# A change to a kernel

A Trainium2 kernel in raw Bass. Each change is traced through the code before it is run; then its result is given, and at the end why.

## The inputs

The reference program's inputs, by name, type and shape:

~~~text
x: float32 [3125, 256]
src: int32 [50000]
dst: int32 [50000]
L0_gnn_weight: float32 [256, 256]
L0_gnn_attn_l: float32 [4, 64]
L0_gnn_attn_r: float32 [4, 64]
L0_ffn_attention_mask: float32 [8, 1, 1, 128]
L0_ffn_wr: float32 [256, 1]
L0_ffn_br: float32 [1]
L0_ffn_w1: float32 [256, 1024]
L0_ffn_b1: float32 [1024]
L0_ffn_w2: float32 [1024, 256]
L0_ffn_b2: float32 [256]
L1_gnn_W: float32 [256, 256]
L1_gnn_b: float32 [256]
L1_ffn_W_fx: float32 [256, 512]
L1_ffn_b_fx: float32 [512]
L1_ffn_W_x: float32 [256, 512]
L1_ffn_b_x: float32 [512]
L1_ffn_W_slice: float32 [64, 64]
L1_ffn_b_slice: float32 [64]
L1_ffn_W_q: float32 [64, 64]
L1_ffn_W_k: float32 [64, 64]
L1_ffn_W_v: float32 [64, 64]
L1_ffn_W_out: float32 [512, 256]
L1_ffn_b_out: float32 [256]
L1_ffn_temperature: float32 [1, 8, 1, 1]
L2_gnn_W: float32 [256, 256]
L2_gnn_b: float32 [256]
L2_ffn_router_w: float32 [8, 256]
L2_ffn_w1: float32 [8, 256, 256]
L2_ffn_b1: float32 [8, 256]
L2_ffn_w2: float32 [8, 256, 256]
L2_ffn_b2: float32 [8, 256]
L3_gnn_W: float32 [256, 8, 32]
L3_gnn_att_src: float32 [8, 32]
L3_gnn_att_dst: float32 [8, 32]
L3_gnn_bias: float32 [256]
L3_ffn_Wr: float32 [256, 8]
L3_ffn_br: float32 [8]
L3_ffn_W1: float32 [8, 256, 512]
L3_ffn_b1: float32 [8, 512]
L3_ffn_W2: float32 [8, 512, 256]
L3_ffn_b2: float32 [8, 256]
L3_ffn_gamma: float32 [256]
L3_ffn_beta: float32 [256]
~~~

## The kernel

This version passes the check below. Parts that the changes do not touch are left out, as marked.

~~~python
import concourse.bass as bass
from concourse import mybir
from contextlib import ExitStack
F32 = mybir.dt.float32
I32 = mybir.dt.int32
BF16 = mybir.dt.bfloat16
ALU = mybir.AluOpType
ACT = mybir.ActivationFunctionType
AX = mybir.AxisListType
ds = bass.ds
P = 128
D = 256
KB = D // P
N_NODES = 3125
N_EDGES = 50000
NT = (N_NODES + P - 1) // P
REST = N_NODES - (NT - 1) * P
CH = 5
NC = NT // CH
CW = CH * P
HALF = CW // 2
ROW = 264
ET = 392
SLOTS = 416
# ... lines 25 to 31 stand in the diff
ORDER = ("g0", "f0", "g1", "t1", "g2", "m2", "g3", "f3", "n3")
GNNS = ("g0", "g1", "g2", "g3")
BIG_NUM = 3.0e38
# ... lines 35 to 40 stand in the diff
    def __init__(self, sem):
        self.sem, self.done, self.turn = sem, 0, 0
    def mark(self, ins):
        ins.then_inc(self.sem, 1)
        self.done += 1
    def sync(self, eng):
        eng.wait_ge(self.sem, self.turn + self.done)
    def step(self, eng, ins):
        self.mark(ins)
        self.sync(eng)
# ... lines 51 to 55 left out
def build(nc, a, out):
    ctx = ExitStack()
    with ctx:
        def sb(name, shape, dt=F32):
            return ctx.enter_context(nc.sbuf_tensor(name, shape, dt))
        sems = {}
        def sem(name):
            if name not in sems:
                sems[name] = ctx.enter_context(nc.semaphore(name))
            return sems[name]
        X = sb("X", [P, NT * D])
        ACC = sb("ACC", [P, NT * ROW])
        BIG = sb("BIG", [P, 12800])
        XS = sb("XS", [P, CH * D])
# ... lines 70 to 72 left out
        WG = sb("WG", [P, KB * 272])
        SW = sb("SW", [P, CH * 512])
# ... lines 75 to 82 stand in the diff
        IOTAB = sb("IOTAB", [P, P], BF16)
        ZEROB = sb("ZEROB", [P, NT], BF16)
# ... lines 85 to 95 left out
        DINV = sb("DINV", [P, NT])
        DEG = sb("DEG", [P, NT])
        SMALL = sb("SMALL", [P, 6 * 200])
        IDN = sb("IDN", [P, 2 * NT], I32)
        SLI = sb("SLI", [P, 4], I32)
        SLF = sb("SLF", [P, 16])
        TMP = sb("TMP", [P, 2 * ROW])
        COEF = sb("COEF", [P, NT])
        CSTB = sb("CSTB", [P, 13 * D])
        B1 = sb("B1", [P, 16])
        PB = [ctx.enter_context(nc.psum_tensor(f"PB{i}", [P, 512], F32)) for i in range(8)]
# ... lines 107 to 112 stand in the diff
        dst2 = SW[:, 0:ET].bitcast(I32)
        dlo = SW[:, ET:2 * ET].bitcast(I32)
        dhi = SW[:, 2 * ET:3 * ET].bitcast(I32)
        dlob = SW[:, 3 * ET:3 * ET + ET // 2].bitcast(BF16)
        dhib = SW[:, 4 * ET:4 * ET + ET // 2].bitcast(BF16)
        HB = 7
        H_TURNS = ET // (2 * HB)
        H_EARLY = 8
        ob = OH[:, 0:HB * P].bitcast(BF16)
        oa = TMP[:, 0:HB * NT].bitcast(BF16)
        slot_src = SW[:, 0:512].bitcast(I32)
        slot_dst = SW[:, 512:1024].bitcast(I32)
        slot_srcf = SW[:, 1024:1536]
        slot_dstf = SW[:, 1536:2048]
# ... lines 127 to 137 left out
        BOUTB = CSTB[:, 11 * D:12 * D]
        LBIAS = CSTB[:, 9 * D:11 * D]
        SWT = BIG[:, :]
        VW, MO, MM = ACC[0:64, 0:2048], ACC[0:64, 2048:3072], ACC[:, 4096:5120]
        TOKT = XS[:, 0:1024]
        WSUM = SMALL[:, 200:712]
        NORM, RN, RNB, KT, VT = SW[0:1, 0:512], SW[0:1, 512:1024], SW[0:64, 512:1024], SW[0:64, 1024:1536], SW[0:64, 1536:2048]
        TOK, QT, ATT, ATTT = XT[0:64, 0:512], XT[0:64, 512:1024], SW[0:64, 0:512], SW[0:64, 2048:2560]
        ROUTER = CSTB[:, 12 * D:12 * D + 16]
        B2D = ACC[0:8 * CH, 0:CH * D]
        COMBW = SMALL[:, 960:960 + P]
        COMB = COMBW[:, 0:8 * CH]
# ... lines 150 to 156 stand in the diff
        def chunks(eng, body):
            with eng.Fori(0, NC - 1) as c:
                body(c, True)
            body(NC - 1, False)
# ... lines 161 to 163 left out
            return (c + 1, j + k - CH) if more else None
        block = ctx.enter_context(nc.Block())
# ... lines 166 to 178 stand in the diff
            sp.dma_start(CSTB[:, D:2 * D], a["L0_gnn_attn_r"].rearrange("h d -> (h d)").partition_broadcast(P)).then_inc(sem("ld_w0"), 16)
            def store_table(st):
                for c in range(NC):
                    sp.wait_ge(sem("rows"), rows_before(st) + AHEAD + (c + 1) * CH)
                    sp.dma_start(table[c * CW:(c + 1) * CW, :].rearrange("(t p) c -> p t c", p=P),
                                 ACC[:, c * CH * ROW:(c + 1) * CH * ROW].rearrange("p (t c) -> p t c", c=ROW)).then_inc(sem("table_stored"), 16)
                    sp.wait_ge(sem("table_stored"), (GNNS.index(st) * NC + c + 1) * 16)
# ... lines 186 to 190 left out
            sp.dma_start(CSTB[:, 2 * D:3 * D], a["L0_ffn_b2"].partition_broadcast(P)).then_inc(sem("ld_f0"), 16)
            sp.dma_start(CSTB[:, 3 * D:4 * D], a["L0_ffn_wr"].rearrange("a b -> (a b)").partition_broadcast(P)).then_inc(sem("ld_f0"), 16)
            sp.dma_start(SLF[:, 15:16], a["L0_ffn_br"].partition_broadcast(P)).then_inc(sem("ld_f0"), 16)
# ... lines 194 to 196 left out
            sp.dma_start(RANKROW, wtab.rearrange("a b -> (a b)").partition_broadcast(P)).then_inc(sem("f0_rankrow"), 16)
# ... lines 198 to 204 stand in the diff
            sp.dma_start(WA[0:64, 2048:4096].rearrange("p (h c) -> p h c", h=8), a["L1_ffn_W_xT"].rearrange("(h p) c -> p h c", p=64)).then_inc(sem("ld_t1"), 16)
# ... lines 206 to 210 left out
            sp.dma_start(BOUTB, a["L1_ffn_b_out"].partition_broadcast(P)).then_inc(sem("ld_t1"), 16)
            sp.dma_start(BFX, a["L1_ffn_b_fx"].rearrange("(a n) -> a n", a=1)).then_inc(sem("ld_t1"), 16)
            sp.dma_start(TEMPC, a["L1_ffn_temperature"].rearrange("a h b c -> (a h b c)").partition_broadcast(P)).then_inc(sem("ld_t1"), 16)
            sp.dma_start(BSL, a["L1_ffn_b_slice"].partition_broadcast(P)).then_inc(sem("ld_t1"), 16)
# ... lines 215 to 221 stand in the diff
            sp.dma_start(WB[:, :].rearrange("p (e b c) -> p e b c", e=8, b=KB), a["L2_ffn_w2"].rearrange("e (b p) c -> p e b c", p=P)).then_inc(sem("ld_m2"), 16)
# ... lines 223 to 225 left out
            sp.wait_ge(sem("m2_b2zero"), 1)
# ... lines 227 to 235 stand in the diff
            sp.wait_ge(sem("f3_chosen"), 1)
            e = [sp.value_load(CHOSEN[0:1, k:k + 1], min_val=0, max_val=7) for k in range(2)]
            one = lambda name, k: a[name][ds(e[k], 1)]
# ... lines 239 to 243 left out
            for k in range(2):
                sp.dma_start(WB[:, k * 1024:(k + 1) * 1024].rearrange("p (b c) -> p b c", b=4),
                             one("L3_ffn_W2", k).rearrange("e (b p) c -> p (e b) c", p=P)).then_inc(sem("ld_f3b"), 16)
                sp.dma_start(CSTB[:, k * D:(k + 1) * D], one("L3_ffn_b2", k).rearrange("e c -> (e c)").partition_broadcast(P)).then_inc(sem("ld_f3b"), 16)
# ... lines 248 to 252 left out
            sp.dma_start(out[(NT - 1) * P:N_NODES, :], X[0:REST, (NT - 1) * D:NT * D]).then_inc(sem("stored"), 16)
            sp.wait_ge(sem("stored"), (NC + 1) * 16)
        @block.gpsimd
        def _(g):
# ... lines 257 to 266 left out
            g.wait_ge(sem("table_stored"), 16 * NC)
            g.wait_ge(sem("ld_idn"), 32)
            for t in range(NT):
                g.indirect_dma_start(out=BIG[:, t * ROW:(t + 1) * ROW], out_offset=None, in_=table,
                                     in_offset=bass.IndirectOffsetOnAxis(ap=IDN[:, t:t + 1], axis=0)).then_inc(sem("g0_gathered"), 16)
                g.indirect_dma_start(out=ACC[:, t * ROW:(t + 1) * ROW], out_offset=None, in_=table,
                                     in_offset=bass.IndirectOffsetOnAxis(ap=IDN[:, NT + t:NT + t + 1], axis=0)).then_inc(sem("g0_gathered"), 16)
            g.wait_ge(sem("slot_tile"), 1)
            for k in range(4):
                g.indirect_dma_start(out=slot_src[:, k * P:(k + 1) * P], out_offset=None, in_=a["src"].rearrange("(t e) -> t e", e=P),
                                     in_offset=bass.IndirectOffsetOnAxis(ap=SLI[:, k:k + 1], axis=0)).then_inc(sem("ld_slots"), 16)
                g.indirect_dma_start(out=slot_dst[:, k * P:(k + 1) * P], out_offset=None, in_=a["dst"].rearrange("(t e) -> t e", e=P),
                                     in_offset=bass.IndirectOffsetOnAxis(ap=SLI[:, k:k + 1], axis=0)).then_inc(sem("ld_slots"), 16)
            def gather_slots(tb, st):
                g.wait_ge(sem("table_stored"), (GNNS.index(tb) + 1) * NC * 16)
                g.wait_ge(sem("slots_ready"), 1)
                g.tensor_copy(IDX[:, 0:GRP], SRCI[:, 0:GRP]).then_inc(sem(f"{st}_ix"), 1)
                with g.Fori(0, TURNS) as i:
                    for q in range(NG):
                        n = i * BODY + q * GRP
                        r = (q + 1) % NG
                        g.wait_ge(sem(f"{st}_mm"), BODY + n - 2 * GRP)
                        g.wait_ge(sem(f"{st}_ix"), i * NG + q + 1)
                        g.tensor_copy(IDX[:, r * GRP:(r + 1) * GRP], SRCI[:, ds(n + GRP, GRP)]).then_inc(sem(f"{st}_ix"), 1)
                        for k in range(q * GRP, (q + 1) * GRP):
# ... lines 292 to 298 stand in the diff
                for j in range(CH):
                    n = c * CH + j
# ... lines 301 to 307 stand in the diff
                                     in_offset=bass.IndirectOffsetOnAxis(ap=IDX[:, k:k + 1], axis=0)).then_inc(sem("a3_in0"), 16)
            with g.Fori(0, NC) as c:
                g.wait_ge(sem("a3_out"), c + 1)
                acc = ACC[:, ds(c * CH * ROW, CH * ROW)].rearrange("p (t c) -> p t c", c=ROW)[:, :, 0:D]
                g.tensor_tensor(acc, acc, CSTB[:, 6 * D:7 * D].unsqueeze(1).to_broadcast([P, CH, D]), ALU.add).then_inc(sem("a3_biased"), 1)
        @block.tensor
        def _(pe):
            pe.sem_inc(sem("tp"), AHEAD)
            pe.wait_ge(sem("cst"), 6)
            def turn(st, c, j):
# ... lines 318 to 320 left out
                for b in range(KB):
                    mm = pe.transpose(PB[j % 2][:, b * P:(b + 1) * P], XS[:, j * D + b * P:j * D + (b + 1) * P], IDENT[:, :])
                mm.then_inc(sem("tp"), 1)
            def project(st, width):
                pe.sem_inc(sem(f"{st}_mm"), AHEAD)
                def body(c, more):
                    for j in range(CH):
                        at = ahead(c, j, 2, more)
                        if at:
                            turn(st, *at)
                        n = c * CH + j
                        pe.wait_ge(sem("xt"), tiles_before(st) + AHEAD + n + 1)
                        pe.wait_ge(sem("rows"), rows_before(st) + AHEAD + n + 1 - CH)
                        for b in range(KB):
                            mm = pe.matmul(PB[2 + j][:, 0:width], XT[:, b * CW + j * P:b * CW + (j + 1) * P],
                                           WG[:, b * GW:b * GW + width], start=(b == 0), stop=(b == KB - 1))
                        mm.then_inc(sem(f"{st}_mm"), 1)
# ... lines 338 to 354 left out
            project("g0", ROW)
# ... lines 356 to 360 left out
            for k in range(4):
# ... lines 362 to 367 stand in the diff
                def body(c, more):
                    pe.wait_ge(sem("xt"), tiles_before(st) + AHEAD + c * CH + CH)
                    pe.wait_ge(*ready1)
                    for h in range(8):
                        n = c * 8 + h
                        pe.wait_ge(sem(f"{st}_act"), AHEAD + n + 1 - 2)
                        for s in range(2):
                            for b in range(KB):
                                mm = pe.matmul(PB[2 + 2 * (h % 2) + s][:, 0:HALF], w1[:, b * 1024 + h * P:b * 1024 + (h + 1) * P],
                                               XT[:, b * CW + s * HALF:b * CW + (s + 1) * HALF], start=(b == 0), stop=(b == KB - 1))
                        mm.then_inc(sem(f"{st}_hid"), 1)
                    if more:
                        for j in range(CH):
                            turn(st, c + 1, j)
                    pe.wait_ge(sem(f"{st}_act"), AHEAD + c * 8 + 8)
                    pe.wait_ge(*ready2)
                    for j in range(CH):
                        n = c * CH + j
                        pe.wait_ge(sem(f"{st}_out"), AHEAD + n + 1 - (1 if j == 0 else 2))
                        for h in range(8):
                            mm = pe.matmul(PB[6 + j % 2][:, 0:D], HT[:, h * CW + j * P:h * CW + (j + 1) * P], w2[:, h * D:(h + 1) * D],
                                           start=(h == 0), stop=(h == 7))
                        mm.then_inc(sem(f"{st}_y"), 1)
                for j in range(CH):
                    turn(st, 0, j)
                chunks(pe, body)
            pe.wait_ge(sem("f0_score"), 1)
            pe.transpose(PB[2][0:NT, 0:P], COEF[:, :], IDENT[:, :]).then_inc(sem("f0_scoreP"), 1)
            pe.wait_ge(sem("ld_f0"), 16 * 6)
            pe.wait_ge(sem("f0_scoreT"), 1)
# ... lines 398 to 413 stand in the diff
                pe.wait_ge(sem("ld_t1"), 16 * 12)
                pe.wait_ge(sem("a1_acc"), BODY + SLOTS)
# ... lines 416 to 445 left out
                def body(c, more):
                    for j in range(CH):
                        for k, part in ((2, lambda cc, jj: turn(st, cc, jj)), (1, logits)):
                            at = ahead(c, j, k, more)
                            if at:
                                part(*at)
                        tokens(c, j)
# ... lines 453 to 480 left out
                for h in range(8):
                    o = slice(h * 64, h * 64 + 64)
                    mm = pe.transpose(PB[6][0:64, o], ATT[:, o], IDENT[0:64, 0:64])
# ... lines 484 to 490 left out
                for n in range(NT):
                    if n > 1:
                        pe.wait_ge(sem(f"{st}_out"), n - 1)
                    for b in range(4):
                        mm = pe.matmul(PB[4 + n % 2][:, 0:D], SWT[:, b * NT * P + n * P:b * NT * P + (n + 1) * P], MM[:, b * D:(b + 1) * D],
# ... lines 496 to 502 stand in the diff
                pe.sem_inc(sem(f"{st}_hid"), AHEAD)
# ... lines 504 to 512 left out
                def body(c, more):
# ... lines 514 to 538 left out
                    pe.transpose(PB[2][:, 0:P], COMBW, IDENT[:, :]).then_inc(sem(f"{st}_combT"), 1)
# ... lines 540 to 546 left out
                chunks(pe, body)
            pe.wait_ge(sem("ld_m2"), 16 * 9)
            experts("m2")
            def sum_attended(st):
                regs = [pe.alloc_register(f"{st}_win{k}") for k in range(GRP)]
                def turned(g, r, first):
                    pe.wait_ge(sem(f"{st}_oh"), g + 1)
                    for s in range(2):
                        if not first:
                            pe.wait_ge(sem(f"{st}_tpc"), 2 * g + s - 1)
                        for k in range(4):
                            o = (r * GRP + s * 4 + k) * P
                            mm = pe.transpose(PB[4 + s][:, k * P:(k + 1) * P], OH4[:, o:o + P], IDENT[:, :])
                        mm.then_inc(sem(f"{st}_turned"), 1)
# ... lines 561 to 567 stand in the diff
                                       AD.rearrange("p (a n) -> p a n", a=2)[:, :, ds(w, 8)], start=True, stop=True)
                    mm.then_inc(sem(f"{st}_ad"), 1)
                pe.sem_inc(sem(f"{st}_mm"), BODY)
# ... lines 571 to 574 left out
                with pe.Fori(0, TURNS) as i:
                    for q in range(NG):
                        g = i * NG + q
                        terms(g + 1, q + 1, (g + 1) * GRP)
                        pe.wait_ge(sem(f"{st}_scaled"), g + 1)
                        for k in range(GRP):
                            if k == 4:
                                turned(g + 2, (q + 2) % NG, False)
                            n = i * BODY + q * GRP + k
                            pe.wait_ge(sem(f"{st}_acc"), BODY + n + 1 - 4)
                            pe.matmul(PB[k % 4][:, 0:ROW], OH4[:, (q * GRP + k) * P:(q * GRP + k + 1) * P],
                                      G[:, (q * GRP + k) * ROW:(q * GRP + k + 1) * ROW], start=True, stop=True).then_inc(sem(f"{st}_mm"), 1)
# ... lines 587 to 594 stand in the diff
            mean = PB[0][0:1, 0:D]
            for t in range(NT):
                pe.matmul(mean, RSTD[:, t:t + 1], X[:, t * D:(t + 1) * D], start=(t == 0), stop=False)
# ... lines 598 to 608 stand in the diff
            mm.then_inc(sem("f3_logits"), 1)
            ffn("f3", WA, WB, (sem("ld_f3a"), 16 * 4), (sem("f3_weights"), 1))
        @block.scalar
        def _(act):
            act.sem_inc(sem("xt"), AHEAD)
            def ln_root(st):
                act.wait_ge(sem("var"), ORDER.index(st) + 1)
# ... lines 616 to 620 left out
            def project(st):
                with act.Fori(0, NC) as c:
                    for j in range(CH):
                        act.wait_ge(sem(f"{st}_mm"), AHEAD + c * CH + j + 1 - CH)
                        to_xt(st, c, j)
            def relus(st):
                act.wait_ge(sem(f"{st}_acc"), BODY + SLOTS)
                with act.Fori(0, NT) as t:
                    act.activation(BIG[:, ds(t * D, D)], ACC[:, ds(t * ROW, D)], ACT.Relu, scale=DINV[:, ds(t, 1)]).then_inc(sem(f"{st}_relu"), 1)
            def ffn(st, func, root=None):
                act.sem_inc(sem(f"{st}_act"), AHEAD)
                def body(c, more, first=False):
                    for h in range(8):
                        act.wait_ge(sem(f"{st}_hid"), AHEAD + c * 8 + h + 1)
                        k = 2 + 2 * (h % 2)
                        for s in range(2):
                            ins = act.activation(HT[:, h * CW + s * HALF:h * CW + (s + 1) * HALF], PB[k + s][:, 0:HALF], func, bias=B1[:, h:h + 1])
                        ins.then_inc(sem(f"{st}_act"), 1)
                        if h == 1 and root and not first:
                            root(c - 1)
                    if more:
                        for j in range(CH):
                            to_xt(st, c + 1, j)
# ... lines 644 to 664 left out
            def slices(st):
# ... lines 666 to 673 left out
                def body(c, more):
                    for j in range(CH):
                        for k, part in ((2, turned), (1, exps)):
                            at = ahead(c, j, k, more)
                            if at:
                                part(*at)
                        to_swt(st, c * CH + j)
# ... lines 681 to 699 left out
            def body(c, more):
                act.wait_ge(sem(f"{st}_sub"), c + 1)
                act.activation(COMB, COMB, ACT.Exp).then_inc(sem(f"{st}_exp"), 1)
                for h in range(16):
                    act.wait_ge(sem(f"{st}_hid"), AHEAD + c * 16 + h + 1)
                    for s in range(2):
                        ins = act.activation(HT[:, (h % 4) * CW + s * HALF:(h % 4) * CW + (s + 1) * HALF], PB[2 + 2 * (h % 2) + s][:, 0:HALF],
                                             ACT.Gelu, bias=B1[:, h:h + 1])
                    ins.then_inc(sem(f"{st}_act"), 1)
                if more:
                    for j in range(CH):
                        to_xt(st, c + 1, j)
# ... lines 712 to 729 left out
            with act.Fori(0, TURNS) as i:
                for q in range(NG):
                    g = i * NG + q
                    copy_turned(g + 2, q % 2)
                    exps(g + 1, (q + 1) % NG)
# ... lines 735 to 741 left out
            def root(c):
                act.wait_ge(sem("var"), ORDER.index("n3") + c + 1)
# ... lines 744 to 747 left out
        def _(v):
# ... lines 749 to 754 stand in the diff
            v.tensor_copy(IOTAB[:, :], IOTA[:, :]).then_inc(sem("iotab"), 1)
            v.wait_ge(sem("ld_dst"), 16)
            line.mark(v.tensor_scalar(dlo, dst2, P - 1, None, ALU.bitwise_and))
            line.step(v, v.tensor_scalar(dhi, dst2, 7, None, ALU.arith_shift_right))
            line.mark(v.tensor_copy(dlob, dlo))
            line.step(v, v.tensor_copy(dhib, dhi))
            v.wait_ge(sem("iotab"), 1)
            def count(first, turns):
                with v.Fori(0, turns) as i:
                    for r in range(2):
                        v.wait_ge(sem("h_used"), (first + i) * 2 + r + 1)
                        at = (first + i) * 2 * HB + r * HB
                        v.tensor_tensor(ob[:, r * HB * P:(r + 1) * HB * P].rearrange("p (k n) -> p k n", k=HB),
                                        IOTAB[:, :].unsqueeze(1).to_broadcast([P, HB, P]),
                                        dlob[:, ds(at, HB)].unsqueeze(2).to_broadcast([P, HB, P]), ALU.is_equal)
# ... lines 770 to 783 left out
            def moments(st):
# ... lines 785 to 794 left out
                v.wait_ge(sem("std"), ORDER.index(st) + 1)
# ... lines 796 to 813 left out
            v.wait_ge(sem("x_padded"), 1)
# ... lines 815 to 818 left out
            def project(st, width, scaled):
                def body(c, more):
                    for j in range(CH):
                        at = ahead(c, j, 3, more)
                        if at:
                            ln_apply(st, *at, False)
                        t = c * CH + j
                        v.wait_ge(sem(f"{st}_mm"), AHEAD + t + 1)
                        if scaled:
                            ins = v.tensor_scalar(tile(ACC, t, width, ROW), PB[2 + j][:, 0:width], DINV[:, ds(t, 1)], None, ALU.mult)
                        else:
                            ins = v.tensor_copy(tile(ACC, t, min(width, ROW), ROW), PB[2 + j][:, 0:min(width, ROW)])
                            if width > ROW:
                                ins = v.tensor_copy(AD[:, ds(t * 8, 8)], PB[2 + j][:, ROW:width])
                        ins.then_inc(sem("rows"), 1)
# ... lines 834 to 846 left out
            line.step(v, v.tensor_copy(SMALL[:, 64:64 + NT].bitcast(I32), SMALL[:, 32:32 + NT]))
            line.step(v, v.tensor_scalar(SMALL[:, 96:96 + NT].bitcast(I32), SMALL[:, 64:64 + NT].bitcast(I32), 7, None, ALU.arith_shift_right))
            line.step(v, v.tensor_copy(SMALL[:, 128:128 + NT], SMALL[:, 96:96 + NT].bitcast(I32)))
# ... lines 850 to 853 left out
            line.step(v, v.tensor_reduce(SLF[:, 0:4], le, AX.X, ALU.add))
# ... lines 855 to 860 stand in the diff
            line.mark(v.tensor_copy(slot_srcf, slot_src))
            line.step(v, v.tensor_copy(slot_dstf, slot_dst))
# ... lines 863 to 871 stand in the diff
            v.wait_ge(sem("slots_ready"), 1)
            v.wait_ge(sem("g0_gathered"), 16 * 2 * NT)
            heads = lambda buf: buf.rearrange("p (t c) -> p t c", c=ROW)
            al = ADS[:, 0:4 * NT].rearrange("p (t h) -> p t h", h=4)
            z2 = SMALL[:, 200:200 + 4 * NT].rearrange("p (t h) -> p t h", h=4)
            line.step(v, v.tensor_tensor(al, heads(ACC[:, :])[:, :, D:D + 4], heads(BIG[:, 0:NT * ROW])[:, :, D + 4:D + 8], ALU.add))
# ... lines 878 to 933 left out
            for c in range(NC):
# ... lines 935 to 940 left out
                for j in range(CH):
                    t = c * CH + j
                    v.wait_ge(sem("f0_y"), t + 1)
                    v.tensor_tensor(TMP[:, (j % 2) * D:(j % 2 + 1) * D], PB[6 + j % 2][:, 0:D], CSTB[:, 2 * D:3 * D], ALU.add).then_inc(sem("f0_out"), 1)
# ... lines 945 to 947 left out
            def sum_slots(st, width):
                v.sem_inc(sem(f"{st}_acc"), BODY)
                def onehot(half, first):
                    v.tensor_tensor(OH[:, half * GRP * P:(half + 1) * GRP * P].rearrange("p (k n) -> p k n", k=GRP),
                                    IOTA[:, :].unsqueeze(1).to_broadcast([P, GRP, P]),
# ... lines 953 to 961 stand in the diff
                        for k in range(GRP):
                            row = v.snap(regs[k], min_val=0, max_val=(NT - 1) * ROW)
                            v.wait_ge(sem(f"{st}_mm"), BODY + n0 + k + 1)
# ... lines 965 to 970 stand in the diff
            def gcn(st, sums, bias):
                moments(st)
                project(st, D, True)
                v.wait_ge(sem("table_stored"), (GNNS.index(st) + 1) * NC * 16)
# ... lines 975 to 977 left out
                with v.Fori(0, NC) as c:
                    line.enter(c, CH)
                    for j in range(CH):
                        t = c * CH + j
                        line.mark(v.scalar_tensor_tensor(tile(ACC, t, D, ROW), bias, T1[:, ds(t, 1)], tile(ACC, t, D, ROW), ALU.mult, ALU.add))
# ... lines 983 to 1022 left out
            def normalise(c, j):
# ... lines 1024 to 1029 left out
                v.tensor_scalar(sm, sm, MASK[:, ds(n, 1)], None, ALU.mult).then_inc(sem(f"{st}_rs"), 1)
                v.wait_ge(sem(f"{st}_rs"), n + 1)
                v.tensor_tensor(g8(w), g8(w), sm.unsqueeze(2).to_broadcast([P, 8, 64]), ALU.mult).then_inc(sem(f"{st}_sw"), 1)
            def body(c, more):
                for j in range(CH):
                    at = ahead(c, j, 3, more)
                    if at:
                        apply(*at)
                    normalise(c, j)
                    at = ahead(c, j, 1, more)
                    if at:
                        shift(*at)
# ... lines 1042 to 1078 left out
            for k in range(4):
                line.mark(v.tensor_copy(MM[0:64, k * D:(k + 1) * D], PB[k][0:64, 0:D]))
                ins = v.tensor_copy(MO[:, k * D:(k + 1) * D], PB[k][0:64, D:2 * D])
            ins.then_inc(sem(f"{st}_mout"), 1)
# ... lines 1083 to 1119 left out
            def body(c, more):
# ... lines 1121 to 1152 left out
                for k in range(3):
                    w = min(512, CH * D - k * 512)
                    xx = X[:, ds(c * CH * D + k * 512, w)]
                    ins = v.tensor_tensor(xx, xx, PB[3 + k][:, 0:w], ALU.add)
                ins.then_inc(sem(f"{st}_b2"), 1)
                v.wait_ge(sem(f"{st}_b2"), AHEAD + c + 1)
                chunk_stats(c)
            with v.Fori(0, NC - 1) as c:
                line.enter(c, per)
                body(c, True)
            line.leave(NC - 1, per)
# ... lines 1164 to 1182 stand in the diff
            line.step(v, v.tensor_tensor(h8(bound), h8(a_dst), UM.unsqueeze(1).to_broadcast([P, NT, 8]), ALU.add))
            line.step(v, v.tensor_scalar(slope, bound, 0.2, None, ALU.mult))
            v.tensor_tensor(bound, bound, slope, ALU.max).then_inc(sem(f"{st}_ad"), 1)
            v.wait_ge(sem("table_stored"), (GNNS.index(st) + 1) * NC * 16)
            line.step(v, v.memset(ACC[:, :], 0.0))
            st = "a3"
            v.sem_inc(sem(f"{st}_acc"), BODY)
            r8 = lambda buf: buf.rearrange("p (k h) -> p k h", h=8)
            def onehot(r, first):
                v.tensor_tensor(OH4[:, r * GRP * P:(r + 1) * GRP * P].rearrange("p (k n) -> p k n", k=GRP),
                                IOTA[:, :].unsqueeze(1).to_broadcast([P, GRP, P]),
                                DREL[:, ds(first, GRP)].unsqueeze(2).to_broadcast([P, GRP, P]), ALU.is_equal).then_inc(sem(f"{st}_oh"), 1)
            def logits(g, r, gathered):
                v.wait_ge(sem(f"{st}_in{r}"), gathered)
# ... lines 1197 to 1204 left out
            def scale(g, r, first, count):
                if first == 0:
                    v.wait_ge(sem(f"{st}_exp"), g + 1)
                for k in range(first, first + count):
                    row = G[:, (r * GRP + k) * ROW:(r * GRP + k + 1) * ROW]
                    chans = row[:, 0:D].rearrange("p (h d) -> p h d", h=8)
                    ins = v.tensor_tensor(chans, chans, row[:, D:D + 8].unsqueeze(2).to_broadcast([P, 8, 32]), ALU.mult)
                if first + count == GRP:
                    ins.then_inc(sem(f"{st}_scaled"), 1)
# ... lines 1214 to 1217 left out
            regs = [v.alloc_register(f"{st}_row{k}") for k in range(GRP)]
            per = 3
            with v.Fori(0, TURNS) as i:
                line.enter(i, per * NG)
                for q in range(NG):
                    g = i * NG + q
                    n0 = i * BODY + q * GRP
                    v.wait_ge(sem(f"{st}_mm"), BODY + n0)
                    onehot((q + 3) % NG, n0 + 3 * GRP)
                    v.load(regs, WROW[0:1, ds(n0, GRP)])
                    for k in range(GRP):
# ... lines 1229 to 1233 left out
                        v.wait_ge(sem(f"{st}_mm"), BODY + n0 + k + 1)
                        v.wait_ge(sem(f"{st}_acc"), BODY + n0 + k)
                        dst = ACC[:, ds(row, ROW)]
                        v.tensor_tensor(dst, dst, PB[k % 4][:, 0:ROW], ALU.add).then_inc(sem(f"{st}_acc"), 1)
            line.leave(TURNS, per * NG)
            v.wait_ge(sem(f"{st}_acc"), BODY + SLOTS)
# ... lines 1240 to 1248 left out
            def body(c, more):
                if more:
                    scaled_sums(c + 1)
                v.wait_ge(sem("a3_biased"), c + 1)
                line.step(v, v.scalar_tensor_tensor(chunk(X, c), chunk(ACC, c, D, ROW), 0.0, chunk(X, c), ALU.max, ALU.add))
                chunk_stats(c)
            scaled_sums(0)
            with v.Fori(0, NC - 1) as c:
                line.enter(c, 1)
                body(c, True)
            line.leave(NC - 1, 1)
            body(NC - 1, False)
            st = "f3"
            moments(st)
# ... lines 1263 to 1273 stand in the diff
            def softmax8(n):
# ... lines 1275 to 1282 left out
            line.step(v, v.tensor_scalar(P2, R, float(N_NODES), None, ALU.mult))
# ... lines 1284 to 1307 left out
            v.scalar_tensor_tensor(CSTB[:, 0:D], CSTB[:, D:2 * D], SMALL[:, 51:52], CSTB[:, 0:D], ALU.mult, ALU.add).then_inc(sem(f"{st}_weights"), 1)
# ... lines 1309 to 1322 left out
            def finish(c):
                v.wait_ge(sem("std"), ORDER.index("n3") + c + 1)
# ... lines 1325 to 1334 left out
            def body(c, first, more):
                v.wait_ge(sem("xs"), tiles_before(st) + c * CH + CH)
                for j in range(CH):
                    line.mark(v.tensor_tensor(tile(ACC, c * CH + j, D, ROW), XS[:, j * D:(j + 1) * D], CSTB[:, 0:D], ALU.add))
                line.sync(v)
                if more:
                    for j in range(CH):
                        ln_apply(st, c + 1, j, False)
                if not first:
                    finish(c - 1)
                for j in range(CH):
                    t = c * CH + j
                    o = tile(ACC, t, D, ROW)
                    v.wait_ge(sem(f"{st}_y"), t + 1)
                    v.tensor_tensor(o, PB[6 + j % 2][:, 0:D], o, ALU.add).then_inc(sem(f"{st}_out"), 1)
                    v.wait_ge(sem(f"{st}_out"), AHEAD + t + 1)
                    v.bn_stats(tile(ST6, t, 6, 6), o).then_inc(sem("bn"), 1)
                out_moments(c)
# ... lines 1353 to 1381 left out
~~~

## The check

Each version is built for the chip and then run in the instruction-level simulator with its race detector on. The run must end, and the outputs must be finite and agree with the reference within bounds. A version can fail by a data race, a semaphore race, a deadlock, NaN or inf, wrong values, a read of memory that it has not written, or a refusal by the build. The simulator fills memory that was never written with NaN and refuses most reads of bytes that still belong to an earlier tile. The race detector takes semaphore waits and drains, with what follows from them, as order. Queue order serves between TensorE's matmuls and transposes, except in the row-tile case below; on another engine it does not order a compute instruction's write after an earlier compute instruction's read, whatever the distance. It also counts as data races, when nothing orders them, two engines on one PSUM bank and 32-partition quadrant, reads included; two matmuls from different row tiles of one tiling mode into one bank and quadrant; and two Pool instructions in which different Q7 cores both read or both write the same 16 partitions, the cores being counted from each operand's start partition. A wait on an engine's compute instruction covers its earlier compute instructions. Most reads of SBUF or PSUM bytes last written under another tensor's name are refused, padding included.

## Change 1, to the kernel above

~~~diff
--- before.py
+++ after.py
@@ -25,7 +25,11 @@
 GRP = 8
 NG = 4
 BODY = GRP * NG
+TG = 6
+RING = TG * GRP
 TURNS = SLOTS // BODY
+T_GROUPS = ET // GRP
+S_GROUPS = SLOTS // GRP
 LN_EPS = 1e-5
 KSEL = 1561
 CAP3 = float(-(-N_NODES * 5 // 4 // 8))
@@ -35,6 +39,8 @@
 AHEAD = 5
 def tiles_before(st):
     return NT * ORDER.index(st)
+def groups_at(q):
+    return (T_GROUPS - q + TG - 1) // TG
 def rows_before(st):
     return NT * GNNS.index(st)
 class Chain:
@@ -75,8 +81,9 @@
         OH = sb("OH", [P, 2 * GRP * P])
         SRCI = sb("SRCI", [P, SLOTS + GRP * NG], I32)
         DREL = sb("DREL", [P, SLOTS + GRP * NG])
-        IDX = sb("IDX", [P, NG * GRP], I32)
+        IDX = sb("IDX", [P, TG * GRP], I32)
         WROW = sb("WROW", [1, 512], I32)
+        TROW = sb("TROW", [1, 512], I32)
         IDENT = sb("IDENT", [P, P])
         ONES = sb("ONES", [P, P])
         IOTA = sb("IOTA", [P, P])
@@ -107,6 +114,10 @@
         table = nc.dram_tensor("table", (NT * P, ROW), F32, kind="Internal").ap()
         wtab = nc.dram_tensor("wtab", (1, NT * P), F32, kind="Internal").ap()
         G = BIG[:, 0:BODY * ROW]
+        GT = BIG[:, 0:RING * ROW]
+        TSRC = CSTB[:, 0:ET + GRP].bitcast(I32)
+        tile_src = SW[:, 2048:2560].bitcast(I32)
+        tile_srcf = SW[:, 0:512]
         RANKROW = BIG[:, 5120:5120 + NT * P]
         JUNK = BIG[:, 5120 + NT * P:5120 + 2 * NT * P]
         HT = BIG[:, 0:8 * CW]
@@ -150,7 +161,7 @@
         COMBT = SMALL[0:8 * CH, 800:800 + P]
         AD = SMALL[:, 0:16 * NT]
         OH4, OHT = WA, WB
-        WHEAD = sb("WHEAD", [1, 512], I32)
+        WHEAD = XS[0:1, 0:512].bitcast(I32)
         WR, BR = CSTB[:, 12 * D + 16:12 * D + 32], CSTB[:, 12 * D + 32:12 * D + 40]
         CHOSEN = sb("CHOSEN", [1, 2], I32)
         dvec = Chain(sem("dve_line"))
@@ -166,13 +177,15 @@
         @block.sync
         def _(sp):
             sp.dma_start(dst2, a["dst"].rearrange("(p c) -> p c", p=P)).then_inc(sem("ld_dst"), 16)
-            sp.wait_ge(sem("x_padded"), 1)
+            sp.wait_ge(sem("x_padded"), 2)
             sp.dma_start(X[:, 0:(NT - 1) * D].rearrange("p (t c) -> p t c", c=D),
                          a["x"][0:(NT - 1) * P, :].rearrange("(t p) c -> p t c", p=P)).then_inc(sem("ld_x"), 16)
             sp.dma_start(X[0:REST, (NT - 1) * D:NT * D], a["x"][(NT - 1) * P:N_NODES, :]).then_inc(sem("ld_x"), 16)
             with nc.allow_non_contiguous_dma(reason="edge index columns"):
                 sp.dma_start(IDN[:, 0:NT], a["dst"][0:NT * P].rearrange("(t p) -> p t", p=P)).then_inc(sem("ld_idn"), 16)
                 sp.dma_start(IDN[:, NT:2 * NT], a["src"][0:NT * P].rearrange("(t p) -> p t", p=P)).then_inc(sem("ld_idn"), 16)
+            sp.dma_start(tile_src[:, 0:3 * P].rearrange("p (k e) -> p k e", k=3), a["src"][0:3 * P * P].rearrange("(k p e) -> p k e", k=3, p=P)).then_inc(sem("ld_tsrc"), 16)
+            sp.dma_start(tile_src[0:ET - 3 * P, 3 * P:4 * P], a["src"][3 * P * P:ET * P].rearrange("(p e) -> p e", e=P)).then_inc(sem("ld_tsrc"), 16)
             wg = WG[:, :].rearrange("p (b c) -> p b c", b=KB)
             sp.dma_start(wg[:, :, 0:D], a["L0_gnn_weight"].rearrange("(b p) c -> p b c", p=P)).then_inc(sem("ld_w0"), 16)
             sp.dma_start(CSTB[:, 0:D], a["L0_gnn_attn_l"].rearrange("h d -> (h d)").partition_broadcast(P)).then_inc(sem("ld_w0"), 16)
@@ -198,7 +211,7 @@
             for n, name in ((4, "L1_gnn_b"), (5, "L2_gnn_b"), (6, "L3_gnn_bias"), (7, "L3_ffn_gamma"), (8, "L3_ffn_beta")):
                 sp.dma_start(CSTB[:, n * D:(n + 1) * D], a[name].partition_broadcast(P)).then_inc(sem("ld_bias"), 16)
             sp.wait_ge(sem("g0_mm"), AHEAD + NT)
-            sp.dma_start(wg[:, :, 0:D], a["L1_gnn_W"].rearrange("(b p) c -> p b c", p=P)).then_inc(sem("ld_w1"), 16)
+            sp.dma_start(wg[:, :, 0:D], a["L1_gnn_W"].rearrange("(b p) c -> p b c", p=P)).then_inc(sem("ld_wg"), 16)
             store_table("g1")
             sp.wait_ge(sem("f0_y"), NT)
             sp.dma_start(WA[:, 1024:2048].rearrange("p (b c) -> p b c", b=KB), a["L1_ffn_W_fx"].rearrange("(b p) c -> p b c", p=P)).then_inc(sem("ld_t1"), 16)
@@ -215,7 +228,7 @@
             sp.wait_ge(sem("t1_mout"), 1)
             sp.dma_start(MM[64:P, :], MO).then_inc(sem("t1_moved"), 16)
             sp.wait_ge(sem("g1_mm"), AHEAD + NT)
-            sp.dma_start(wg[:, :, 0:D], a["L2_gnn_W"].rearrange("(b p) c -> p b c", p=P)).then_inc(sem("ld_w2"), 16)
+            sp.dma_start(wg[:, :, 0:D], a["L2_gnn_W"].rearrange("(b p) c -> p b c", p=P)).then_inc(sem("ld_wg"), 16)
             store_table("g2")
             sp.wait_ge(sem("t1_out"), NT)
             sp.dma_start(WA[:, :].rearrange("p (e b c) -> p e b c", e=8, b=KB), a["L2_ffn_w1"].rearrange("e (b p) c -> p e b c", p=P)).then_inc(sem("ld_m2"), 16)
@@ -227,9 +240,10 @@
             for j in range(CH):
                 sp.dma_start(B2D[j * 8:(j + 1) * 8, j * D:(j + 1) * D], a["L2_ffn_b2"]).then_inc(sem("ld_m2"), 16)
             sp.wait_ge(sem("g2_mm"), AHEAD + NT)
-            sp.dma_start(wg[:, :, 0:D], a["L3_gnn_W"].rearrange("(b p) h d -> p b (h d)", p=P)).then_inc(sem("ld_w3"), 16)
-            sp.dma_start(CSTB[:, 0:D], a["L3_gnn_att_src"].rearrange("h d -> (h d)").partition_broadcast(P)).then_inc(sem("ld_w3"), 16)
-            sp.dma_start(CSTB[:, D:2 * D], a["L3_gnn_att_dst"].rearrange("h d -> (h d)").partition_broadcast(P)).then_inc(sem("ld_w3"), 16)
+            sp.dma_start(wg[:, :, 0:D], a["L3_gnn_W"].rearrange("(b p) h d -> p b (h d)", p=P)).then_inc(sem("ld_wg"), 16)
+            sp.wait_ge(sem("a2_ix"), T_GROUPS + 1)
+            sp.dma_start(CSTB[:, 0:D], a["L3_gnn_att_src"].rearrange("h d -> (h d)").partition_broadcast(P)).then_inc(sem("ld_wg"), 16)
+            sp.dma_start(CSTB[:, D:2 * D], a["L3_gnn_att_dst"].rearrange("h d -> (h d)").partition_broadcast(P)).then_inc(sem("ld_wg"), 16)
             store_table("g3")
             sp.dma_start(WR.rearrange("p (b e) -> p b e", b=KB), a["L3_ffn_Wr"].rearrange("(b p) e -> p b e", p=P)).then_inc(sem("ld_wr"), 16)
             sp.dma_start(BR, a["L3_ffn_br"].partition_broadcast(P)).then_inc(sem("ld_wr"), 16)
@@ -292,7 +306,25 @@
                             g.indirect_dma_start(out=G[:, k * ROW:(k + 1) * ROW], out_offset=None, in_=table,
                                                  in_offset=bass.IndirectOffsetOnAxis(ap=IDX[:, k:k + 1], axis=0)).then_inc(sem(f"{st}_in{q}"), 16)
                 g.wait_ge(sem(f"{st}_ix"), TURNS * NG + 1)
-            gather_slots("g1", "a1")
+            def gather_tiles(tb, st):
+                g.wait_ge(sem("table_stored"), (GNNS.index(tb) + 1) * NC * 16)
+                g.wait_ge(sem("slots_ready"), 1)
+                g.tensor_copy(IDX[:, 0:GRP], TSRC[:, 0:GRP]).then_inc(sem(f"{st}_ix"), 1)
+                def body(i, groups):
+                    for q in range(groups):
+                        n = (i * TG + q) * GRP
+                        r = (q + 1) % TG
+                        g.wait_ge(sem(f"{st}_mm"), BODY + n - 2 * GRP)
+                        g.wait_ge(sem(f"{st}_ix"), i * TG + q + 1)
+                        g.tensor_copy(IDX[:, r * GRP:(r + 1) * GRP], TSRC[:, ds(n + GRP, GRP)]).then_inc(sem(f"{st}_ix"), 1)
+                        for k in range(q * GRP, (q + 1) * GRP):
+                            g.indirect_dma_start(out=GT[:, k * ROW:(k + 1) * ROW], out_offset=None, in_=table,
+                                                 in_offset=bass.IndirectOffsetOnAxis(ap=IDX[:, k:k + 1], axis=0)).then_inc(sem(f"tiles_in{q}"), 16)
+                with g.Fori(0, T_GROUPS // TG) as i:
+                    body(i, TG)
+                body(T_GROUPS // TG, T_GROUPS % TG)
+                g.wait_ge(sem(f"{st}_ix"), T_GROUPS + 1)
+            gather_tiles("g1", "a1")
             g.sem_inc(sem("t1_wsum"), AHEAD)
             g.wait_ge(sem("t1_fold"), 1)
             with g.Fori(0, NC) as c:
@@ -301,7 +333,7 @@
                     g.wait_ge(sem("t1_sw"), n + 1)
                     g.wait_ge(sem("t1_wsum"), AHEAD + n)
                     g.tensor_tensor(WSUM, WSUM, SW[:, j * 512:(j + 1) * 512], ALU.add).then_inc(sem("t1_wsum"), 1)
-            gather_slots("g2", "a2")
+            gather_tiles("g2", "a2")
             gather_slots("g3", "a3")
             for k in range(GRP):
                 g.indirect_dma_start(out=G[:, k * ROW:(k + 1) * ROW], out_offset=None, in_=table,
@@ -362,6 +394,10 @@
                 pe.transpose(PB[4][:, k * P:(k + 1) * P], slot_srcf[:, k * P:(k + 1) * P], IDENT[:, :])
                 pe.transpose(PB[5][:, k * P:(k + 1) * P], slot_dstf[:, k * P:(k + 1) * P], IDENT[:, :])
                 mm = pe.matmul(PB[6][0:1, k * P:(k + 1) * P], SLF[:, 4 + k:5 + k], IDENT[:, :], start=True, stop=True)
+                pe.matmul(PB[3][0:1, k * P:(k + 1) * P], SLF[:, 8 + k:9 + k], IDENT[:, :], start=True, stop=True)
+            pe.wait_ge(sem("tile_rows"), 1)
+            for k in range(4):
+                mm = pe.transpose(PB[7][:, k * P:(k + 1) * P], tile_srcf[:, k * P:(k + 1) * P], IDENT[:, :])
             mm.then_inc(sem("slotsT"), 1)
             def ffn(st, w1, w2, ready1, ready2):
                 pe.sem_inc(sem(f"{st}_hid"), AHEAD)
@@ -398,16 +434,25 @@
             ffn("f0", WA, WB, (sem("ld_f0"), 16 * 6), (sem("ld_f0"), 16 * 6))
             def sum_slots(st, width):
                 pe.sem_inc(sem(f"{st}_mm"), BODY)
-                with pe.Fori(0, TURNS) as i:
-                    for q in range(NG):
-                        pe.wait_ge(sem(f"{st}_in{q}"), 16 * GRP * (i + 1))
-                        pe.wait_ge(sem(f"{st}_oh"), i * NG + q + 1)
+                regs = [pe.alloc_register(f"{st}_tile{k}") for k in range(GRP)]
+                def body(i, groups, tiles):
+                    for q in range(groups):
+                        n0 = (i * TG + q) * GRP
+                        if q < tiles:
+                            pe.wait_ge(sem(f"tiles_in{q}"), 16 * GRP * (i + 1 + (st == "a2") * groups_at(q)))
+                        pe.wait_ge(sem(f"{st}_oh"), i * TG + q + 1)
+                        pe.load(regs, TROW[0:1, ds(n0, GRP)])
                         for k in range(GRP):
-                            n = i * BODY + q * GRP + k
-                            pe.wait_ge(sem(f"{st}_acc"), BODY + n + 1 - GRP)
+                            t = pe.snap(regs[k], min_val=0, max_val=(RING - 1) * ROW)
+                            pe.wait_ge(sem(f"{st}_acc"), BODY + n0 + k + 1 - GRP)
                             pe.matmul(PB[k][:, 0:width], OH[:, ((q % 2) * GRP + k) * P:((q % 2) * GRP + k + 1) * P],
-                                      G[:, (q * GRP + k) * ROW:(q * GRP + k) * ROW + width], start=True, stop=True).then_inc(sem(f"{st}_mm"), 1)
-            pe.wait_ge(sem("ld_w1"), 16)
+                                      GT[:, ds(t, width)], start=True, stop=True).then_inc(sem(f"{st}_mm"), 1)
+                with pe.Fori(0, S_GROUPS // TG) as i:
+                    body(i, TG, TG)
+                body(S_GROUPS // TG, S_GROUPS % TG, T_GROUPS % TG)
+                for r in regs:
+                    pe.free_register(r)
+            pe.wait_ge(sem("ld_wg"), 16)
             project("g1", D)
             sum_slots("a1", D)
             def slices(st):
@@ -496,7 +541,7 @@
                                        start=(b == 0), stop=(b == 3))
                     mm.then_inc(sem(f"{st}_y"), 1)
             slices("t1")
-            pe.wait_ge(sem("ld_w2"), 16)
+            pe.wait_ge(sem("ld_wg"), 32)
             project("g2", D)
             sum_slots("a2", D)
             def experts(st):
@@ -561,7 +606,7 @@
                 def terms(g, r, n0):
                     pe.wait_ge(sem(f"{st}_tpc"), 2 * g + 2)
                     pe.wait_ge(sem(f"{st}_z"), g)
-                    pe.load(regs, WHEAD[0:1, ds(n0, GRP)] if not isinstance(n0, int) else WHEAD[0:1, n0:n0 + GRP])
+                    pe.load(regs, WHEAD[0:1, ds(n0, GRP)])
                     for k in range(GRP):
                         w = pe.snap(regs[k], min_val=0, max_val=(NT - 1) * 8)
                         mm = pe.matmul(PB[6 + r % 2][:, k * 16:k * 16 + 16].rearrange("p (a h) -> p a h", a=2), OHT[:, ((r % 2) * GRP + k) * P:((r % 2) * GRP + k + 1) * P],
@@ -587,8 +632,8 @@
             pe.wait_ge(sem("g3_weights"), 1)
             project("g3", 272)
             pe.wait_ge(sem("g3_umax"), 1)
-            pe.transpose(PB[0][0:8, 0:P], SMALL[:, 800:808], IDENT[:, :]).then_inc(sem("g3_uT"), 1)
-            pe.wait_ge(sem("g3_udiag"), 1)
+            pe.transpose(PB[0][0:8, 0:P], SMALL[:, 800:808], IDENT[:, :]).then_inc(sem("g3_u"), 1)
+            pe.wait_ge(sem("g3_umax"), 2)
             pe.matmul(PB[0][:, 0:8], ONES[0:8, :], SMALL[0:8, 816:824], start=True, stop=True).then_inc(sem("g3_u"), 1)
             sum_attended("a3")
             pe.wait_ge(sem("f3_stats"), 1)
@@ -598,11 +643,11 @@
             for b in range(KB):
                 mm = pe.matmul(PB[0][0:1, b * P:(b + 1) * P], SMALL[:, 0:1], ONES[:, :], start=False, stop=(b == KB - 1))
             mm.then_inc(sem("f3_mean"), 1)
-            pe.wait_ge(sem("f3_meanrow"), 1)
+            pe.wait_ge(sem("f3_mean_sb"), 1)
             for b in range(KB):
                 mm = pe.matmul(PB[3 + b][:, 0:P], OH[0:1, D + b * P:D + (b + 1) * P], ONES[0:1, :], start=True, stop=True)
-            mm.then_inc(sem("f3_meancol"), 1)
-            pe.wait_ge(sem("f3_meanb"), 1)
+            mm.then_inc(sem("f3_mean"), 1)
+            pe.wait_ge(sem("f3_mean_sb"), 2)
             pe.wait_ge(sem("ld_wr"), 32)
             for b in range(KB):
                 mm = pe.matmul(PB[2][:, 0:8], OH[:, b * P:(b + 1) * P], WR[:, b * 8:b * 8 + 8], start=(b == 0), stop=(b == KB - 1))
@@ -749,6 +794,7 @@
             line = dvec
             v.sem_inc(sem("rows"), AHEAD)
             v.memset(X[:, (NT - 1) * D:NT * D], 0.0).then_inc(sem("x_padded"), 1)
+            v.memset(tile_src, 0).then_inc(sem("x_padded"), 1)
             line.mark(v.memset(ZEROB[:, :], 0.0))
             v.wait_ge(sem("cst"), 6)
             line.sync(v)
@@ -855,6 +901,12 @@
             line.step(v, v.tensor_tensor(SLF[:, 8:12], IOTAP[:, :], SLF[:, 0:4], ALU.subtract))
             line.step(v, v.tensor_scalar(SLF[:, 8:12], SLF[:, 8:12], float(ET - 1), None, ALU.min))
             v.tensor_copy(SLI[:, :], SLF[:, 8:12]).then_inc(sem("slot_tile"), 1)
+            line.step(v, v.tensor_scalar(SMALL[:, 0:4], SLF[:, 8:12], 1366.0, None, ALU.mult))
+            line.step(v, v.tensor_copy(SMALL[:, 4:8].bitcast(I32), SMALL[:, 0:4]))
+            line.step(v, v.tensor_scalar(SMALL[:, 8:12].bitcast(I32), SMALL[:, 4:8].bitcast(I32), 16, None, ALU.arith_shift_right))
+            line.step(v, v.tensor_copy(SMALL[:, 0:4], SMALL[:, 8:12].bitcast(I32)))
+            line.step(v, v.scalar_tensor_tensor(SLF[:, 8:12], SMALL[:, 0:4], -float(RING), SLF[:, 8:12], ALU.mult, ALU.add))
+            line.mark(v.tensor_scalar(SLF[:, 8:12], SLF[:, 8:12], float(ROW), None, ALU.mult))
             line.mark(v.tensor_scalar(SLF[:, 4:8], SLF[:, 0:4], float(ROW), None, ALU.mult))
             line.step(v, v.tensor_scalar(SLF[:, 0:4], SLF[:, 0:4], float(P), None, ALU.mult))
             v.wait_ge(sem("ld_slots"), 8 * 16)
@@ -863,9 +915,13 @@
             for k in range(4):
                 ins = v.tensor_scalar(slot_dstf[:, k * P:(k + 1) * P], slot_dstf[:, k * P:(k + 1) * P], SLF[:, k:k + 1], None, ALU.subtract)
             ins.then_inc(sem("slot_rows"), 1)
+            v.wait_ge(sem("ld_tsrc"), 32)
+            v.tensor_copy(tile_srcf, tile_src).then_inc(sem("tile_rows"), 1)
             v.wait_ge(sem("slotsT"), 1)
             v.tensor_copy(SRCI[:, 0:SLOTS], PB[4][:, 0:SLOTS])
             v.tensor_copy(DREL[:, 0:SLOTS], PB[5][:, 0:SLOTS])
+            v.tensor_copy(TSRC[:, 0:ET + GRP], PB[7][:, 0:ET + GRP])
+            v.tensor_copy(TROW[:, :], PB[3][0:1, 0:512])
             v.memset(SRCI[:, SLOTS:], 0)
             v.memset(DREL[:, SLOTS:], -1.0)
             v.tensor_copy(WROW[:, :], PB[6][0:1, 0:512]).then_inc(sem("slots_ready"), 1)
@@ -953,9 +1009,9 @@
                                     DREL[:, ds(first, GRP)].unsqueeze(2).to_broadcast([P, GRP, P]), ALU.is_equal).then_inc(sem(f"{st}_oh"), 1)
                 onehot(0, 0)
                 regs = [v.alloc_register(f"{st}_row{k}") for k in range(GRP)]
-                with v.Fori(0, TURNS) as i:
-                    for q in range(NG):
-                        n0 = i * BODY + q * GRP
+                def body(i, groups):
+                    for q in range(groups):
+                        n0 = (i * TG + q) * GRP
                         v.wait_ge(sem(f"{st}_mm"), BODY + n0)
                         onehot((q + 1) % 2, n0 + GRP)
                         v.load(regs, WROW[0:1, ds(n0, GRP)])
@@ -965,6 +1021,9 @@
                             v.wait_ge(sem(f"{st}_acc"), BODY + n0 + k)
                             dst = ACC[:, ds(row, width)]
                             v.tensor_tensor(dst, dst, PB[k][:, 0:width], ALU.add).then_inc(sem(f"{st}_acc"), 1)
+                with v.Fori(0, S_GROUPS // TG) as i:
+                    body(i, TG)
+                body(S_GROUPS // TG, S_GROUPS % TG)
                 v.wait_ge(sem(f"{st}_acc"), BODY + SLOTS)
                 for r in regs:
                     v.free_register(r)
@@ -1164,19 +1223,19 @@
             body(NC - 1, False)
             line.sync(v)
             st = "g3"
-            v.tensor_scalar(WHEAD[:, :], WROW[:, :], 255, None, ALU.bitwise_and).then_inc(sem(f"{st}_whead"), 1)
             moments(st)
-            v.wait_ge(sem("ld_w3"), 16 * 3)
+            v.wait_ge(sem("ld_wg"), 16 * 5)
             attention_columns(lambda b, k: WG[:, b * GW + D + 8 * k:b * GW + D + 8 * k + 8], CSTB[:, 0:D], CSTB[:, D:2 * D], 8, "g3_weights")
             project(st, 272, False)
             v.wait_ge(sem("rows"), rows_before(st) + AHEAD + NT)
+            line.step(v, v.tensor_scalar(WHEAD, WROW[:, :], 255, None, ALU.bitwise_and))
             UM = SMALL[:, 800:808]
             line.step(v, v.tensor_reduce(UM, ACC[:, :].rearrange("p (t c) -> p c t", c=ROW)[:, D:D + 8, :], AX.X, ALU.max))
             v.sem_inc(sem(f"{st}_umax"), 1)
-            v.wait_ge(sem(f"{st}_uT"), 1)
+            v.wait_ge(sem(f"{st}_u"), 1)
             line.step(v, v.tensor_reduce(SMALL[0:8, 808:809], PB[0][0:8, 0:P], AX.X, ALU.max))
-            v.tensor_scalar(SMALL[0:8, 816:824], IDENT[0:8, 0:8], SMALL[0:8, 808:809], None, ALU.mult).then_inc(sem(f"{st}_udiag"), 1)
-            v.wait_ge(sem(f"{st}_u"), 1)
+            v.tensor_scalar(SMALL[0:8, 816:824], IDENT[0:8, 0:8], SMALL[0:8, 808:809], None, ALU.mult).then_inc(sem(f"{st}_umax"), 1)
+            v.wait_ge(sem(f"{st}_u"), 2)
             line.step(v, v.tensor_copy(UM, PB[0][:, 0:8]))
             h8 = lambda buf: buf.rearrange("p (t h) -> p t h", h=8)
             a_dst, bound, slope = AD[:, 0:8 * NT], AD[:, 8 * NT:16 * NT], SMALL[:, 850:850 + 8 * NT]
@@ -1263,11 +1322,11 @@
             line.sync(v)
             v.tensor_reduce(SMALL[:, 0:1], NMR[:, :], AX.X, ALU.add).then_inc(sem(f"{st}_stats"), 1)
             v.wait_ge(sem(f"{st}_mean"), 1)
-            v.tensor_scalar(OH[0:1, D:2 * D], PB[0][0:1, 0:D], 1.0 / N_NODES, None, ALU.mult).then_inc(sem(f"{st}_meanrow"), 1)
-            v.wait_ge(sem(f"{st}_meancol"), 1)
+            v.tensor_scalar(OH[0:1, D:2 * D], PB[0][0:1, 0:D], 1.0 / N_NODES, None, ALU.mult).then_inc(sem(f"{st}_mean_sb"), 1)
+            v.wait_ge(sem(f"{st}_mean"), 2)
             for b in range(KB):
                 ins = v.tensor_copy(OH[:, b * P:(b + 1) * P], PB[3 + b][:, 0:P])
-            ins.then_inc(sem(f"{st}_meanb"), 1)
+            ins.then_inc(sem(f"{st}_mean_sb"), 1)
             R, S1, P2 = SMALL[:, 16:24], SMALL[:, 24:25], SMALL[:, 32:40]
             v.wait_ge(sem(f"{st}_logits"), 1)
             v.wait_ge(sem("ld_wr"), 32)
~~~

### Trace

1. The hunks in order.
   - Constants: TG=6, RING=48, T_GROUPS=49, S_GROUPS=52, and `groups_at`.
   - Buffers: IDX grows from 32 to 48 columns and TROW is new. GT lies over BIG[0:12672], TSRC over CSTB[0:400], tile_src over SW[2048:2560], tile_srcf over SW[0:512]. WHEAD moves into XS.
   - sync: `x_padded` 2, two `ld_tsrc` loads, `ld_w1/2/3` merged into `ld_wg`, and a wait on `a2_ix`.
   - gpsimd: `gather_tiles` for a1 and a2.
   - tensor: rows into PB[3], transposes into PB[7], `sum_slots` with register offsets, and merged `g3_u` and `f3_mean`.
   - vector: memset of tile_src, the modulo arithmetic, new copies, six groups per trip, WHEAD moved, and semaphores renamed.

2. Space. IDX adds 64 bytes per partition; TROW adds 2048 and the removed WHEAD frees 2048. GT needs 48*264 = 12672 of BIG's 12800 columns.

3. Where does tile_src come from? The memset covers 512 columns and gives the second `x_padded`. sync waits for 2, then loads [128, 384] and [8, 128]: 49152 + 1024 = 50176 = 392*128 elements. Partitions 8 and up of the last block stay zero. DVE's own `x_padded` wait for 1 is met by the earlier memset on the same queue. `ld_tsrc` 32 is the full total of both loads, so no partial fill can pass it.

4. Does tile_srcf overwrite slot_src too early? `line.mark(v.tensor_copy(slot_srcf, slot_src))` is followed by a step that waits for both copies, and the gathers were awaited with `ld_slots`. Only then is SW[0:512] rewritten. PE reads slot_srcf at 1024, which does not overlap.

5. The modulo. For tile t, q = (t*1366)>>16. t=47: 64202>>16 = 0. t=48: 65568>>16 = 1. t=95: 129770 gives 1; t=96: 131136 gives 2. t=383: 523178 is below 524288, giving 7; t=384: 524544 gives 8; t=391: 534106 gives 8. All products stay under 2^24, where the Trainium skill says the VectorE's fp32 arithmetic is exact for integers. The shift is on int32. The offset is (t-48q)*264, at most 12408, equal to the snap's `(RING - 1) * ROW`. The SLI copy reads SLF[8:12] several synced steps before that is rewritten. Whether SMALL[0:12] holds anything needed later is in left-out lines.

6. PB[3] and PB[7]. PB[3] belongs to project's banks PB[2..6], as PB[4..6] do; PE's wait before these writes is left out. PB[7] is written after `tile_rows`, which DVE gives after all its earlier reads. The increment `slotsT` now sits on the last transpose, and matmuls complete in order, so PB[3..7] are ready. The next users of those banks are f0's matmuls, which need f0's normalised X, produced by DVE after these copies. `tile_rows` precedes DVE's wait on `slotsT`, so there is no cycle.

7. TSRC over CSTB[0:400]. `PB[7][:, 0:ET + GRP]` gives tiles 0..391 and eight zero columns. Last gather, g=48: n=384 copies columns 392..399, all written. CSTB[2D:] begins at 512, so f0's biases are clear of it. The L3 loads wait for `a2_ix` 50 = 1 + 49 copies, so the final TSRC read is done. `store_table("g2")` stands earlier on sync, so the gather can finish. BFX, TEMPC and BSL are defined in left-out lines.

8. Can a gather overwrite a ring slot still to be used? Slot s of window w uses tile s-w, with w at most 24 by WROW's bound. Group n overwrites tiles n-48..n-41; the last user of n-41 is slot n-17. `BODY + n - 2 * GRP` with the initial 32 demands n-16 completed matmuls, slots 0..n-17. First trip: n=0, 8, 16 pass after the initial increment; n=24 needs 8 matmuls. At n=48, 32 are done, and tile 7 can be used at slot 31 at latest. At n=384, 368 are done, and tile 343 is last used at slot 367. Exact, with no slack, but closed.

9. Does PE read a tile before it arrives? Slot group g uses tiles up to 8g+7 and PE waits for gather group g, having waited for all before. Trip 0, q=0: 128. Trip 7, q=5: 1024. Tail i=8: q=0 waits 1152, and q=1..3 need no new tile since the highest is 391. `groups_at(0)` = 54//6 = 9 and `groups_at(1)` = 53//6 = 8, matching the increments in a1, so a2's targets start right. Could the next trip's DMAs fill a wait? Group g+6 issues only after matmuls of group g+3, past the wait in question.

10. IDX reuse. The copy for g+1 overwrites the columns of g-5. The mm wait at g puts groups up to g-3 complete, each after its tile DMAs landed. The `_ix` wait g+1 covers the copy that feeds the current DMAs. There is no deadlock: gather g needs matmul groups up to g-3, which need only gathers up to g-3.

11. One-hot halves. Six is even and the tail starts at group 48, so `q % 2` continues. DVE waits for all slots below n0 before rewriting the half of group g-1. PE's `_oh` count g+1 matches. Sums end at 8*48 + 32 = 416. DREL is read to column 423 of 448. TROW's copy precedes slots_ready and every `_oh`.

12. The wider BIG region 8448..12672. For a1, f0's JUNK and RANKROW uses precede g1's rows and table. For a2, SWT is read by PE in t1 before g2's matmuls, rows and `table_stored`. `relus` waits for all 416 sums.

13. Merged semaphores. `ld_wg` targets 16, 32, 80; each next load waits for the previous project's matmuls. `g3_u` and `g3_umax` alternate 1, 1, 2, 2; `f3_mean` and `f3_mean_sb` likewise. The `g3_whead` increment is gone; no printed line waits on it.

14. WHEAD in XS is written after all g3 rows, so PE's transposes of XS are over. 264w & 255 = 8w, at most 192. DVE steps before `a3_oh`, which PE awaits. Hidden a3 lines might touch XS; none printed does.

15. Weighing: the riskiest new access is the ring overwrite, closed exactly by `g.wait_ge(sem(f"{st}_mm"), BODY + n - 2 * GRP)`. What remains is in unseen lines and the larger number of snaps per loop body. The forecast is a pass.

Verdict before the run: it passes the check (chance of passing: 77 in 100).

### Result

The version passed the check.

## Why change 1 passed

A near version failed with a data race:

~~~text
RaceCondition: Single-core race (core 0)
WRITE(CSTB) without proper synchronization with prior op READ(CSTB) which is Pool instruction #970, but this WRITE is only synchronized with Pool instructions through #961. The current op is SDMA packets on HWDGE queue of SP (qSPDynamicHW) engines 0,1,2,3,4,5,6,7,8,9,10,11,12,13,14,15 (#64 on engine 0).
Prior Instruction I-990 :  PL TensorCopy wait:S[a2_ix]>=49 out=[dt.int32@IDX_set+8:[[48, 128], [1, 8]]] in=[dt.int32@CSTB_set+392:[[3328, 128], [1, 8]]]  update:S[a2_ix]++1
[cut]
~~~

From that version to this one:

~~~diff
--- before.py
+++ after.py
@@ -242,5 +242,5 @@
             sp.wait_ge(sem("g2_mm"), AHEAD + NT)
             sp.dma_start(wg[:, :, 0:D], a["L3_gnn_W"].rearrange("(b p) h d -> p b (h d)", p=P)).then_inc(sem("ld_wg"), 16)
-            sp.wait_ge(sem("a2_acc"), BODY + SLOTS)
+            sp.wait_ge(sem("a2_ix"), T_GROUPS + 1)
             sp.dma_start(CSTB[:, 0:D], a["L3_gnn_att_src"].rearrange("h d -> (h d)").partition_broadcast(P)).then_inc(sem("ld_wg"), 16)
             sp.dma_start(CSTB[:, D:2 * D], a["L3_gnn_att_dst"].rearrange("h d -> (h d)").partition_broadcast(P)).then_inc(sem("ld_wg"), 16)
~~~

TSRC lies over `CSTB[:, 0:ET + GRP]`, and the L3 attention rows are later loaded over it. The riskiest reader is the look-ahead copy of the last gather group. At n = 384, `g.tensor_copy(IDX[:, r * GRP:(r + 1) * GRP], TSRC[:, ds(n + GRP, GRP)])` reads columns 392 to 399 into IDX columns 8 to 15, and no tile gather uses them.

The copy raises `a2_ix` from 49 to 50. sync's `sp.wait_ge(sem("a2_ix"), T_GROUPS + 1)` waits for that 50th increment before loading, so every Pool read of TSRC in a2 is over.

The near version waited for `a2_acc` at `BODY + SLOTS`, 448. That proves all sums, hence all gathers, done. The last eight gathers are issued after the copy, but they need only the 49th copy, and their DMA completions do not show that copy 50 finished.

The message fits: the prior read is `CSTB_set+392` with `wait:S[a2_ix]>=49`, Pool instruction #970, ordered only through #961. #961 is likely copy 49, with eight gathers between. The racing write is likely the load of `CSTB[:, D:2 * D]`, columns 256 to 511; its destination is not printed.

The detector's rule, from the check and message, is that a wait orders only what it proves complete.

On a chip. No chip run of this version is shown, and a pass in the simulator leaves that open.

The trace in hindsight. Step 7 decided the case: it found the last copy at columns 392 to 399 and the count 50 = 1 + 49, the wait whose absence made the near version race. Step 15 ranked the ring overwrite as riskiest; its count is exact, but the near run failed on the TSRC overlay instead.

Steps 5, 6, 7 and 14 leaned on left-out lines, for SMALL, PE's wait before it writes PB[3], BFX and its neighbours, and XS in a3. The pass settles these for the simulator, along with the snaps left open in step 15. Whether the near version's race would change any output is not shown; the eight copied indices feed no tile gather.

To carry over. When a look-ahead index copy reads a buffer that a later DMA overwrites, check that the DMA waits on an increment that covers the copy, its own last one or that of a later compute instruction of the same engine, or is ordered after it through a drain; here completion of the gathers and sums did not cover a final copy that feeds none of them.
